# A change to a kernel

A Trainium2 kernel in raw Bass. Each change is traced through the code before it is run; then its result is given, and at the end why.

## The inputs

From the reference program:

~~~python
kernel_name = 'mk_lm_tower_d1_tok_ids512_r4_39fc0e'
~~~

The reference program's inputs, by name, type and shape:

~~~text
x: int32 [16, 128]
L0_tok_token_table: float32 [15, 128]
L0_tok_pos_table: float32 [1024, 128]
L0_tok_row_table: float32 [30, 64]
L0_tok_col_table: float32 [30, 64]
L0_tok_w_spatial: float32 [128, 128]
L0_tok_ln_gamma: float32 [128]
L0_tok_ln_beta: float32 [128]
L0_attn_W_q: float32 [128, 128]
L0_attn_W_k: float32 [128, 128]
L0_attn_W_v: float32 [128, 128]
L0_attn_W_o: float32 [128, 128]
L0_attn_ln_gamma: float32 [128]
L0_attn_ln_beta: float32 [128]
L0_ffn_g1: float32 [128, 8]
L0_ffn_g2: float32 [8, 128, 8]
L0_ffn_W1: float32 [8, 8, 128, 256]
L0_ffn_b1: float32 [8, 8, 256]
L0_ffn_W2: float32 [8, 8, 256, 128]
L0_ffn_b2: float32 [8, 8, 128]
~~~

## The kernel

This version passes the check below. Parts that the changes do not touch are left out, as marked.

~~~python
from contextlib import ExitStack
import numpy as np
import concourse.bass as bass
from concourse import mybir
F32 = mybir.dt.float32
BF16 = mybir.dt.bfloat16
I32 = mybir.dt.int32
U32 = mybir.dt.uint32
ALU = mybir.AluOpType
ACT = mybir.ActivationFunctionType
AX_X = mybir.AxisListType.X
PAD, BOS, EOS, ROW, SEP = 10, 11, 12, 13, 14
# ... lines 13 to 16 left out
BELOW_ALL = -3.0e38
def tower_kernel(nc, x, token_table, pos_table, row_table, col_table, w_spatial, tok_gamma, tok_beta,
                 W_q, W_k, W_v, W_o, attn_gamma, attn_beta, g1, g2, W1, b1, W2, b2, out):
    B, T = x.shape
    D = token_table.shape[1]
# ... lines 22 to 28 left out
    G = g1.shape[1]
    E = g2.shape[2]
    NE = G * E
    NR = 1 + G
    FF = W1.shape[3]
    FC = FF // 128
    P = 128
    N = B * T
    CH = 4
    NCH = B // CH
    PICKS = 4
    REGION = N + P
    ROWLEN = D + 4
# ... lines 42 to 47 left out
    x_rows = nc.dram_tensor("dispatched_rows", [NE * REGION + P, ROWLEN], F32, kind="Internal").ap()
    y_rows = nc.dram_tensor("expert_outputs", [N * PICKS, D], F32, kind="Internal").ap()
    with ExitStack() as ctx:
        def sb(name, shape, dt=F32):
            return ctx.enter_context(nc.sbuf_tensor(name, shape, dt))
# ... lines 53 to 73 left out
        earlier = sb("earlier", [P, P], BF16)
# ... lines 75 to 83 left out
        w_T = sb("w_T", [P, 5, P])
# ... lines 85 to 97 left out
        combine = sb("combine", [P, B, NE])
# ... lines 99 to 121 left out
        xa = take([P, CH, D])
        xaT = take([P, 2, P])
# ... lines 124 to 131 left out
        cx = take([P, 2, D])
        cxT = take([P, P])
# ... lines 134 to 149 left out
        pad_at = take([1, NE], I32)
        y_in = experts[:].rearrange("p e w -> p (e w)")[:, 0:N * PICKS].rearrange("p (c n) -> p c n", c=NCH)
        y = sb("y", [P, CH, D])
# ... lines 153 to 159 stand in the diff
        oh = [sb(f"oh{i}", [P, CH * NR, E]) for i in range(2)]
        top = [sb(f"top{i}", [P, CH * NR]) for i in range(2)]
        topi = sb("topi", [P, CH * NR])
# ... lines 163 to 172 stand in the diff
        pick_row = sb("pick_row", [P, CH, PICKS], U32)
        payload = sb("payload", [P, CH, PICKS, ROWLEN])
        ones_ne = sb("ones_ne", [P, NE])
        pad_rows = sb("pad_rows", [P, ROWLEN])
        S = [psum("S0"), psum("S1")]
        PT = [psum("PT0"), psum("PT1")]
        M0, M1, M2, M3 = psum("M0"), psum("M1"), psum("M2"), psum("M3")
        spread_bank, emb_bank = (S[0], S[1], PT[0], PT[1]), (M0, M1, M2, M3)
        x_bank, h_bank, y_bank = S, (PT, (M0, M1)), (M2, M3)
        names = {}
        def s(name):
            if name not in names:
                names[name] = sem(name)
            return names[name]
        def at(t, b):
            return t[:, b] if isinstance(b, int) else t[:, bass.ds(b, 1)].squeeze(1)
        def some(t, b, n):
            return t[:, b:b + n] if isinstance(b, int) else t[:, bass.ds(b, n)]
        def ge(eng, name, n):
            if not (isinstance(n, int) and n <= 0):
                eng.wait_ge(s(name), n)
# ... lines 194 to 197 left out
        class Steps:
            def __init__(self, eng, name, per):
                self.eng, self.sem, self.per, self.k, self.round = eng, s(name), per, 0, 0
            def start(self, r):
                assert self.k in (0, self.per), (self.k, self.per)
                self.k, self.round = 0, r
            def did(self, ins):
                ins.then_inc(self.sem, 1)
                self.k += 1
            def ready(self):
                self.eng.wait_ge(self.sem, self.round * self.per + self.k)
# ... lines 209 to 214 stand in the diff
        block = ctx.enter_context(nc.Block())
        @block.sync
        def _(sp):
            sp.wait_ge(s("ids_zero"), 1)
            for k in range(3):
                sp.dma_start(ids[32 * k:32 * k + B, :], x).then_inc(s("ids_in"), 16)
            for i, w in enumerate((w_spatial, W_q, W_k, W_v, W_o)):
# ... lines 222 to 229 left out
            sp.dma_start(g12[:, 0:G], g1).then_inc(s("g_in"), 16)
            for g in range(G):
                sp.dma_start(g12[:, G + g * E:G + (g + 1) * E], g2[g]).then_inc(s("g_in"), 16)
# ... lines 233 to 240 left out
            sp.dma_start(x_rows[NE * REGION:NE * REGION + P, :], pad_rows[:]).then_inc(s("padded_first"), 16)
            row_regs = [sp.alloc_register(f"row{r}") for r in range(RING)]
            pad_regs = [sp.alloc_register(f"pad{r}") for r in range(RING)]
            def pad(r, name):
                row = sp.snap(pad_regs[r], min_val=0, max_val=NE * REGION - P)
                sp.dma_start(x_rows[bass.ds(row, P), :], pad_rows[:]).then_inc(s(name), 16)
            def rows_in(it, r):
                row = sp.snap(row_regs[r], min_val=0, max_val=NE * REGION)
                ge(sp, f"y_stored{r}", it * 16)
                sp.dma_start(x_t[:, r, :], x_rows[bass.ds(row, P), :]).then_inc(s(f"tile_loaded{r}"), 16)
# ... lines 251 to 256 left out
            sp.wait_ge(s("dispatched"), 16 * B * PICKS)
# ... lines 258 to 275 left out
            for c in range(NCH):
                sp.dma_start(y_in[:, c, :].rearrange("p (q n) -> p q n", q=CH),
                             y_rows[c * CH * P * PICKS:(c + 1) * CH * P * PICKS, :].rearrange(
                                 "(q p j) d -> p q (j d)", j=PICKS, q=CH)).then_inc(s(f"y_in{c}"), 16)
        @block.gpsimd
        def _(pool):
# ... lines 282 to 303 left out
            for k in range(3):
                nc.gpsimd.affine_select(out=pick_seq[:], in_=pick_seq[:], compare_op=ALU.not_equal, fill=1.0,
                                        base=-32 * k, pattern=[[-1, B]], channel_multiplier=1
# ... lines 307 to 314 left out
            nc.gpsimd.affine_select(out=earlier[:], in_=ones[:], compare_op=ALU.is_gt, fill=0.0, base=0,
                                    pattern=[[1, P]], channel_multiplier=-1).then_inc(s("router_consts"), 1)
            nc.gpsimd.iota(descending[:], pattern=[[-1, E]], base=E, channel_multiplier=0,
                           allow_small_or_imprecise_dtypes=True).then_inc(s("router_consts"), 1)
            nc.gpsimd.iota(region_start[:], pattern=[[REGION, NE]], base=0, channel_multiplier=0,
                           allow_small_or_imprecise_dtypes=True).then_inc(s("router_consts"), 1)
            nc.gpsimd.iota(destination[:], pattern=[[P * PICKS, B], [1, PICKS]], base=0, channel_multiplier=PICKS
                           ).then_inc(s("router_consts"), 1)
# ... lines 323 to 329 stand in the diff
            pool.wait_ge(s("pad_zero"), 1)
            nc.gpsimd.memset(pad_rows[:, D:D + 1].bitcast(I32), N * PICKS).then_inc(s("pad_rows_ready"), 1)
            pool.wait_ge(s("embedded"), B)
# ... lines 333 to 335 left out
            def keys(b, j):
                pool.wait_ge(s("qkT"), b + 1)
                for k in range(2):
                    nc.gpsimd.tensor_tensor(k_heads[:, j % 2, 4 * k:4 * k + 4, :],
# ... lines 340 to 367 stand in the diff
                pool.reg_mov(out_tiles[k], 1)
            with pool.Fori(0, NT // RING) as it:
                for r in range(RING):
                    pool.wait_ge(s(f"y_tile{r % 2}"), out_tiles[r % 2])
                    pool.reg_add(out_tiles[r % 2], out_tiles[r % 2], 1)
                    nc.gpsimd.indirect_dma_start(
                        y_rows, bass.IndirectOffsetOnAxis(ap=x_t[:, r, D:D + 1].bitcast(U32), axis=0),
# ... lines 375 to 377 left out
        def _(pe):
            pe.wait_ge(s("ident_ready"), 1)
            pe.wait_ge(s("w_in"), 16 * 7)
            for i in range(4):
                nc.tensor.transpose(M0[:, 128 * i:128 * i + 128], w_raw[:, i, :], ident[:]).then_inc(s("wT"), 1)
            nc.tensor.transpose(M1[:, 0:128], w_raw[:, 4, :], ident[:]).then_inc(s("wT"), 1)
            nc.tensor.transpose(M2[:, 0:MAX_H], rc_raw[:, :], ident[0:MAX_H, 0:MAX_H]).then_inc(s("wT"), 1)
            pe.wait_ge(s("rcT_ready"), 2)
            pe.wait_ge(s("w_T"), 1)
            nc.tensor.matmul(M2[0:96, 0:D], rc_T[:, :], w_T[:, W_SP, :], start=True, stop=True
                             ).then_inc(s("table_proj"), 1)
            pe.wait_ge(s("seq_consts"), 3)
            for c in range(NCH):
# ... lines 391 to 394 left out
            for k in range(FC):
                nc.tensor.transpose(M3[:, 128 * k:128 * k + NE],
# ... lines 397 to 399 left out
            pe.wait_ge(s("w_T"), 5)
            pe.wait_ge(s("b1T"), FC)
            for c in range(NCH):
                pe.wait_ge(s("onehot"), c + 1)
                for q in range(CH):
                    nc.tensor.matmul(emb_bank[c][:, 128 * q:128 * q + 128], onehot[:, c * CH + q, :], table[:, :],
# ... lines 406 to 411 stand in the diff
                ge(pe, "v_heads", b)
                nc.tensor.matmul(M1[:, 0:128], w_T[:, W_Q, :], xaT[:, j % 2, :], start=True, stop=True)
                nc.tensor.matmul(M1[:, 128:256], w_T[:, W_K, :], xaT[:, j % 2, :], start=True, stop=True)
                nc.tensor.matmul(M1[:, 256:384], xaT[:, j % 2, :], w_T[:, W_V, :], start=True, stop=True
                                 ).then_inc(s("qkv_ps"), 1)
            def scores(b, j):
                pe.wait_ge(s("qkT"), b + 1)
                for k in range(2):
                    pe.wait_ge(s("k_heads"), 2 * b + k + 1)
                    ge(pe, "probs", 2 * b - 1 + k)
                    nc.tensor.matmul(S[k][:, :], qkT[:, j % 2, 0, :], k_heads[:, j % 2, 4 * k:4 * k + 4, :].rearrange(
                        "p h s -> p (h s)"), start=True, stop=True).then_inc(s(f"scores{k}"), 1)
            def probs_transpose(b, j):
                for k in range(2):
                    pe.wait_ge(s("probs"), 2 * b + k + 1)
                    ge(pe, f"probsT{k}", b)
                    for i in range(4):
                        ins = nc.tensor.transpose(PT[k][:, 128 * i:128 * i + 128], probs[:, j % 2, 4 * k + i, :],
                                                  ident[:])
                    ins.then_inc(s(f"probsT_ps{k}"), 1)
            def context(b, j):
# ... lines 433 to 439 stand in the diff
                                           v_heads[:, j % 2, h, :], probsT[:, h, :], start=True, stop=True)
                ins.then_inc(s("cT_ps"), 1)
            def context_back(b, j):
                pe.wait_ge(s("cT_heads"), b + 1)
# ... lines 444 to 454 stand in the diff
                pe.wait_ge(s("xf"), CH * (c + 1))
                for q in range(CH):
                    ins = nc.tensor.transpose(M2[:, 128 * q:128 * q + 128], xf[:, q, :], ident[:])
                ins.then_inc(s("xfT_ps"), 1)
            def router_logits(c):
                pe.wait_ge(s("g_in"), 16 * (1 + G))
                pe.wait_ge(s("xfT"), c + 1)
                for q in range(CH):
                    ins = nc.tensor.matmul(M2[:, NR * E * q:NR * E * (q + 1)], xfT[:, q, :], g12[:], start=True,
# ... lines 464 to 470 stand in the diff
                    o = M2[:, NE * q:NE * (q + 1)]
                    nc.tensor.matmul(o, ones[:], picked_before[:], start=True, stop=False)
                    for q2 in range(q):
                        nc.tensor.matmul(o, ones[:], picked[:, q2, :], start=False, stop=False)
                    ins = nc.tensor.matmul(o, earlier[:], picked[:, q, :], start=False, stop=True)
                ins.then_inc(s("rank_ps"), 1)
            def chunk(c):
                last = isinstance(c, int) and c == NCH - 1
                post = not (isinstance(c, int) and c == 0)
                for j in range(CH):
                    b = c * CH + j
                    probs_transpose(b, j)
                    if not (last and j + 2 >= CH):
# ... lines 484 to 500 stand in the diff
            x_transpose(1, 1)
            qkv(1, 1)
            chunk(0)
# ... lines 504 to 512 stand in the diff
            pe.wait_ge(s("tile_tab"), 2)
            for k in range(2):
                nc.tensor.matmul(M2[0:1, 128 * k:128 * k + 128], tile_tab[:, k:k + 1], ident[:], start=True,
                                 stop=True).then_inc(s("tab_ps"), 1)
# ... lines 517 to 526 left out
            def tile_down(it, r):
                e = pe.snap(regs[r], min_val=0, max_val=NE - 1)
                ge(pe, f"y_tile{r % 2}", it * (RING // 2) + r // 2)
                w2 = experts[:, bass.ds(e, 1), FF + FC:EW].squeeze(1).rearrange("p (c d) -> p c d", c=FC)
                for k in range(FC):
                    pe.wait_ge(s(f"hT{k}"), it * RING + r + 1)
                    ins = nc.tensor.matmul(y_bank[r % 2][:, 0:128], hT_t[:, r % 2, k, :], w2[:, k, :],
                                           start=(k == 0), stop=(k == FC - 1))
                ins.then_inc(s("y_ps"), 1)
# ... lines 536 to 541 left out
            def tiles(it, last):
# ... lines 543 to 549 left out
            pe.wait_ge(s("combine"), NCH)
            for c in range(NCH):
                ge(pe, "combT", c)
                for q in range(CH):
                    ins = nc.tensor.transpose(S[0][0:NE, 128 * q:128 * q + 128], combine[:, c * CH + q, :], ident[:])
                ins.then_inc(s("combT_ps"), 1)
                pe.wait_ge(s("combT"), c + 1)
                ge(pe, "bias_added", c)
                for q in range(CH):
                    ins = nc.tensor.matmul(S[1][:, 128 * q:128 * q + 128], combT[:, 128 * q:128 * q + 128], b2_sb[:],
                                           start=True, stop=True)
                ins.then_inc(s("bias_ps"), 1)
            pe.wait_ge(s("bias_added"), NCH)
            pe.wait_ge(s("table_ready"), 3)
            pe.wait_ge(s("experts_in"), 16 * 2 * G)
# ... lines 565 to 572 left out
        def _(act):
            act.wait_ge(s("wT"), 5)
            for i in range(5):
                src = M0[:, 128 * i:128 * i + 128] if i < 4 else M1[:, 0:128]
                nc.scalar.activation(w_T[:, i, :], src, ACT.Copy, scale=HD ** -0.5 if i == W_Q else 1.0
                                     ).then_inc(s("w_T"), 1)
            def x_copy(b, j):
                act.wait_ge(s("xaT_ps"), b + 1)
                nc.scalar.copy(xaT[:, j % 2, :], M0[:, 0:128]).then_inc(s("xaT"), 1)
            def qkv_copy(b, j):
                act.wait_ge(s("qkv_ps"), b + 1)
                nc.scalar.copy(qkT[:, j % 2, :, :].rearrange("p k t -> p (k t)"), M1[:, 0:256]).then_inc(s("qkT"), 1)
                if isinstance(b, int) and b == 0:
# ... lines 586 to 588 left out
            def exps(b, j, k):
                act.wait_ge(s("neg_max"), 2 * b + k + 1)
                for i in range(4):
                    ins = nc.scalar.activation(probs[:, j % 2, 4 * k + i, :], S[k][:, 128 * i:128 * i + 128], ACT.Exp,
                                               bias=neg_max[:, j % 2, 4 * k + i:4 * k + i + 1])
                ins.then_inc(s("probs"), 1)
            def probsT_copy(b, j):
                for k in range(2):
                    act.wait_ge(s(f"probsT_ps{k}"), b + 1)
                    ge(act, "cT_ps", b)
                    nc.scalar.copy(probsT[:, 4 * k:4 * k + 4, :].rearrange("p h t -> p (h t)"), PT[k][:, :]
                                   ).then_inc(s(f"probsT{k}"), 1)
            def context_copy(b, j):
                act.wait_ge(s("cT_ps"), b + 1)
# ... lines 603 to 609 stand in the diff
                ge(act, "y", b - CH + 1)
                nc.scalar.activation(xa[:, j, :], at(h, b), ACT.Identity, bias=some(xa_shift, b, 1),
                                     scale=some(xa_rstd, b, 1)).then_inc(s("xa"), 1)
            def attention_normed(c):
                act.wait_ge(s("y_moments"), c + 1)
                ge(act, "h1_kept", c)
                for q in range(CH):
                    nc.scalar.activation(yn[:, q, :], y[:, q, :], ACT.Identity, bias=shift[:, q:q + 1],
                                         scale=rstd[:, q:q + 1]).then_inc(s("y_norm"), 1)
            def keep_hidden(c):
                act.wait_ge(s("h1_here"), c + 1)
                nc.scalar.copy(some(h, c * CH, CH), yn[:]).then_inc(s("h1_kept"), 1)
            def hidden_normed(c):
                act.wait_ge(s("h1_moments"), c + 1)
                ge(act, "payload_copied", c * CH)
                for q in range(CH):
                    nc.scalar.activation(xf[:, q, :], yn[:, q, :], ACT.Identity, bias=shift[:, q:q + 1],
                                         scale=rstd[:, q:q + 1]).then_inc(s("xf"), 1)
            def xfT_copy(c):
# ... lines 629 to 635 stand in the diff
                    nc.scalar.copy(payload[:, q, :, 0:D], xf[:, q, :].unsqueeze(1).broadcast_to([P, PICKS, D])
                                   ).then_inc(s("payload_copied"), 1)
            def gaps(c):
                act.wait_ge(s("top_gap"), c + 1)
                nc.scalar.activation(w_pair[1][:], w_pair[1][:], ACT.Exp).then_inc(s("gap_exp"), 1)
            def chunk(c):
                last = isinstance(c, int) and c == NCH - 1
                post = not (isinstance(c, int) and c == 0)
                for j in range(CH):
                    b = c * CH + j
# ... lines 646 to 673 stand in the diff
            x_copy(0, 0)
            qkv_copy(0, 0)
            x_copy(1, 1)
            qkv_copy(1, 1)
            exps(0, 0, 0)
            exps(0, 0, 1)
            chunk(0)
# ... lines 681 to 686 stand in the diff
            xfT_copy(NCH - 1)
            gaps(NCH - 1)
            payloads(NCH - 1, range(CH))
# ... lines 690 to 692 left out
            for r in range(RING):
                row = act.snap(regs[r], min_val=0, max_val=NE * REGION - P)
                act.dma_start(x_rows[bass.ds(row, P), :], pad_rows[:]).then_inc(s("padded_third"), 16)
            for c in range(NCH):
                act.wait_ge(s("combT_ps"), c + 1)
                ge(act, "bias_ps", c)
                nc.scalar.copy(combT[:], S[0][0:NE, 0:512]).then_inc(s("combT"), 1)
            act.wait_ge(s("experts_in"), 16 * 2 * G)
            act.wait_ge(s("b1T"), FC)
            def w1_copy(r, i):
                e = act.snap(regs[r], min_val=0, max_val=NE - 1)
                if i is not None:
                    ge(act, "hT0", i - W_BUFS + 1)
# ... lines 706 to 716 left out
            def tiles(it, last):
# ... lines 718 to 737 left out
            act.wait_ge(s("stored"), 16 * NCH)
        @block.vector
        def _(dve):
# ... lines 741 to 780 left out
            V.tensor_copy(rc_T[0:HALF, 32:32 + MAX_H], M2[0:HALF, 0:MAX_H]).then_inc(s("rcT_ready"), 1)
            V.tensor_copy(rc_T[HALF:D, 64:64 + MAX_W], M2[HALF:D, 0:MAX_W]).then_inc(s("rcT_ready"), 1)
# ... lines 783 to 790 left out
            for k, most in ((1, MAX_H - 1), (2, MAX_W - 1)):
                part = slice(32 * k, 32 * k + 32)
                V.tensor_tensor(fl[k][part, :], run[k][part, 0:T], grid[part, :], ALU.mult).then_inc(s("emit"), 1)
# ... lines 794 to 807 left out
            V.tensor_copy(table[32:64, :], M2[32:64, 0:D]).then_inc(s("table_full"), 1)
            V.tensor_copy(table[64:96, :], M2[64:96, 0:D]).then_inc(s("table_full"), 1)
            dve.wait_ge(s("b1T_ps"), FC)
            for k in range(FC):
                V.tensor_copy(experts[:, :, FF + k], M3[:, 128 * k:128 * k + NE]).then_inc(s("b1T"), 1)
# ... lines 813 to 821 left out
            for c in range(NCH):
                dve.wait_ge(s("embedded"), c * CH + CH)
                V.tensor_tensor(h[:, c * CH:(c + 1) * CH, :], emb_bank[c][:, :].rearrange("p (a d) -> p a d", a=CH),
                                wide_d(pos, CH), ALU.add).then_inc(s("emb_done"), 1)
# ... lines 826 to 828 left out
            dve.wait_ge(s("emb_stats"), B)
# ... lines 830 to 832 left out
            for q in range(B):
                ins = V.tensor_scalar(h[:, q, :], h[:, q, :], mean[:, q:q + 1], rstd[:, q:q + 1], ALU.subtract,
# ... lines 835 to 837 left out
            V.tensor_tensor(h[:], h[:], wide_d(bet_t, B), ALU.add).then_inc(s("h0_here"), 1)
            dve.wait_ge(s("h0_here"), 1)
            for q in range(B):
                ins = V.bn_stats(stats[:, q, :], h[:, q, :])
            ins.then_inc(s("h0_stats"), 1)
            dve.wait_ge(s("h0_stats"), 1)
            mean_var(1, B, xa_mean[:])
            inv_std(1, B, xa_rstd[:])
            V.scalar_tensor_tensor(xa_shift[:], xa_mean[:], -1.0, xa_rstd[:], ALU.mult, ALU.mult
                                   ).then_inc(s("xa_moments"), 1)
            LN_ROUNDS = 2
            def maxima(b, j):
                for k in range(2):
                    dve.wait_ge(s(f"scores{k}"), b + 1)
                    V.tensor_reduce(neg_max[:, j % 2, 4 * k:4 * k + 4], S[k][:, :].rearrange("p (h s) -> p h s", h=4),
                                    AX_X, ALU.max, negate=True).then_inc(s("neg_max"), 1)
            def normed_context(b, j):
                heads = M3[:, 256:512].rearrange("p (h d) -> p h d", d=HG)
                dve.wait_ge(s("c_ps"), b + 1)
                V.reciprocal(row_inv[:, j % 2, :], heads[:, :, HD]).then_inc(s("row_inv"), 1)
                dve.wait_ge(s("row_inv"), b + 1)
                V.tensor_tensor(cx[:, j % 2, :].rearrange("p (h d) -> p h d", d=HD),
                                heads[:, :, 0:HD],
# ... lines 861 to 877 stand in the diff
                                       ).then_inc(s(name), 1)
            def attention_moments(c):
                dve.wait_ge(s("y_stats"), c * CH + CH)
                ge(dve, "xf", c * CH)
                mean_var(c * 2 + LN_ROUNDS, CH, mean[:, 0:CH])
                inv_std(c * 2 + LN_ROUNDS, CH, rstd[:, 0:CH], (0,))
            def attention_inv_std(c):
                inv_std(c * 2 + LN_ROUNDS, CH, rstd[:, 0:CH], (1, 2))
                for_act("y_moments")
            def hidden(c):
                dve.wait_ge(s("y_norm"), c * CH + CH)
                after.start(c)
                after.then(V.tensor_tensor(yn[:], yn[:], wide_d(gam_a, CH), ALU.mult))
                after.then(V.tensor_tensor(yn[:], yn[:], wide_d(bet_a, CH), ALU.add))
                V.tensor_tensor(yn[:], yn[:], some(h, c * CH, CH), ALU.add).then_inc(s("h1_here"), 1)
            def hidden_moments(c):
                dve.wait_ge(s("h1_here"), c + 1)
                for q in range(CH):
                    V.bn_stats(stats[:, CH + q, :], yn[:, q, :]).then_inc(s("h1_stats"), 1)
                dve.wait_ge(s("h1_stats"), c * CH + CH)
                mean_var(c * 2 + LN_ROUNDS + 1, CH, mean[:, 0:CH], CH)
            def hidden_inv_std(c):
                inv_std(c * 2 + LN_ROUNDS + 1, CH, rstd[:, 0:CH])
                for_act("h1_moments")
            RG = CH * NR
            def wide(v):
                return v.unsqueeze(2).broadcast_to([P, RG, E])
            def best(src, one_hot, value):
                route.then(V.tensor_reduce(value[:], src[:], AX_X, ALU.max))
                route.then(V.tensor_tensor(rt_a[:], src[:], wide(value[:]), ALU.is_ge))
                route.then(V.tensor_tensor(rt_b[:], rt_a[:], descending[:].unsqueeze(1).broadcast_to([P, RG, E]),
# ... lines 909 to 932 stand in the diff
                route.then(V.tensor_tensor(rt_a[:], oh[0][:], oh[1][:], ALU.add))
                times(by_tile(picked[:]), experts_of(rt_a), groups_of(rt_a)).then_inc(s("picked"), 1)
            def pair_weights(c):
                dve.wait_ge(s("rank_ps"), c + 1)
                V.tensor_tensor(slot[:], M2[:, 0:CH * NE].rearrange("p (a e) -> p a e", a=CH),
                                region_start[:].unsqueeze(1).broadcast_to([P, CH, NE]), ALU.add
                                ).then_inc(s("slot"), 1)
# ... lines 940 to 960 stand in the diff
                                            w_pair[k][:].rearrange("p (a r) -> p a r", r=NR)[:, :, 1:NR]))
                rows_of(0)
            def placing(c):
                rows_of(1)
                for k in range(2):
                    place.then(V.tensor_tensor(pg_prod[:], per_group[:],
                                               groups_of(oh[k]).unsqueeze(2).broadcast_to([P, CH, 4, G]), ALU.mult))
                    place.then(V.tensor_reduce(pick_vals[:, :, k, :], pg_prod[:], AX_X, ALU.add))
                ge(dve, "dispatched", c * (16 * CH * PICKS))
                for k in range(2):
                    V.tensor_tensor(payload[:, :, 2 * k:2 * k + 2, D + 1], pick_vals[:, :, k, 2:4],
                                    w_pair[k][:].rearrange("p (a r) -> p a r", r=NR)[:, :, 0:1].broadcast_to(
                                        [P, CH, 2]), ALU.mult).then_inc(s("payload_ready"), 1)
                V.tensor_copy(pick_row[:].rearrange("p a (k i) -> p a k i", k=2), pick_vals[:, :, :, 0:2]
# ... lines 975 to 986 stand in the diff
                for j in range(CH):
# ... lines 988 to 1015 stand in the diff
            dve.wait_ge(s("counts_ps"), 1)
            counts = picked_n[:]
            tt.then(V.tensor_copy(counts, M2[:, 448:512]))
            tt.then(V.tensor_scalar(tile_cnt_i[:], counts, float(P - 1), None, ALU.add))
            tt.then(V.tensor_scalar(tile_cnt_i[:], tile_cnt_i[:], 7, None, ALU.logical_shift_right))
            tt.then(V.tensor_copy(tile_cnt[:], tile_cnt_i[:]))
            tt.then(V.tensor_tensor_scan(tile_end[:], ones_ne[:], tile_cnt[:], 0.0, ALU.mult, ALU.add))
            tt.then(V.tensor_scalar(tile_le[:], tile_end[:], lane[:, 0:1], None, ALU.is_le))
            tt.then(V.tensor_reduce(tile_tab[:, 0:1], tile_le[:], AX_X, ALU.add))
            V.tensor_tensor(pad_at[0:1, :], counts[0:1, :], region_start[0:1, :], ALU.add
                            ).then_inc(s("table_ready"), 1)
            tt.then(V.tensor_tensor(tile_lc[:], tile_le[:], tile_cnt[:], ALU.mult))
            tt.then(V.tensor_reduce(tile_tab[:, 2:3], tile_lc[:], AX_X, ALU.add))
            tt.then(V.tensor_tensor(tile_tab[:, 3:4], lane[:], tile_tab[:, 2:3], ALU.subtract))
            tt.then(V.tensor_scalar(tile_tab[:, 3:4], tile_tab[:, 3:4], float(P), None, ALU.mult))
            tt.then(V.scalar_tensor_tensor(tile_tab[:, 1:2], tile_tab[:, 0:1], float(REGION), tile_tab[:, 3:4],
                                           ALU.mult, ALU.add))
            V.tensor_scalar(tile_tab[:, 1:2], tile_tab[:, 1:2], float(NE * REGION), None, ALU.min
                            ).then_inc(s("tile_tab"), 1)
            V.tensor_scalar(tile_tab[:, 0:1], tile_tab[:, 0:1], float(NE - 1), None, ALU.min
                            ).then_inc(s("tile_tab"), 1)
# ... lines 1037 to 1043 stand in the diff
                V.tensor_tensor(h[:, c * CH:(c + 1) * CH, :], h[:, c * CH:(c + 1) * CH, :],
                                S[1][:, :].rearrange("p (a d) -> p a d", a=CH), ALU.add).then_inc(s("bias_added"), 1)
            def xT_copy(it, r):
                dve.wait_ge(s("xT_t_ps"), it * RING + r + 1)
                V.tensor_copy(xT_t[:, r % 2, :], x_bank[r % 2][:, 0:128]).then_inc(s("xT_t"), 1)
            def relu(it, r):
                dve.wait_ge(s("h_ps1"), it * RING + r + 1)
                V.tensor_scalar(hT_t[:, r % 2, 1, :], h_bank[1][r % 2][:, 0:128],
                                w_now[:, r % W_BUFS, FF + 1:FF + 2], 0.0, ALU.add, ALU.max).then_inc(s("hT1"), 1)
            def outputs(it, r):
                ge(dve, f"y_stored{r}", it * 16)
                dve.wait_ge(s("y_ps"), it * RING + r + 1)
                V.tensor_scalar(y_t[:, r, :], y_bank[r % 2][:, 0:128], x_t[:, r, D + 1:D + 2], None, ALU.mult
                                ).then_inc(s(f"y_tile{r % 2}"), 1)
            def ahead(stage, it, r, last):
                if r < RING:
                    stage(it, r)
                elif not last:
                    stage(it + 1, r - RING)
            def tiles(it, last):
# ... lines 1064 to 1076 left out
            for c in range(NCH):
# ... lines 1078 to 1081 left out
                for j in range(PICKS):
                    ins = V.tensor_tensor(hc, hc, picks[:, :, j, :], ALU.add)
                    if j < PICKS - 1:
                        fin.then(ins)
                ins.then_inc(s("summed"), 1)
# ... lines 1087 to 1107 left out
~~~

## The check

Each version is built for the chip and then run in the instruction-level simulator with its race detector on. The run must end, and the outputs must be finite and agree with the reference within bounds. A version can fail by a data race, a semaphore race, a deadlock, NaN or inf, wrong values, a read of memory that it has not written, or a refusal by the build. The simulator fills memory that was never written with NaN and refuses most reads of bytes that still belong to an earlier tile.

## Change 1, to the kernel above

~~~diff
--- before.py
+++ after.py
@@ -153,7 +153,8 @@
         yn = sb("yn", [P, CH, D])
         xf = sb("xf", [P, CH, D])
         xfT = sb("xfT", [P, CH, P])
-        logits = sb("logits", [P, CH * NR, E])
+        comb_b = sb("comb_b", [P, CH, NE])
+        comb_g = sb("comb_g", [P, 2, CH, G])
         rt_a = sb("rt_a", [P, CH * NR, E])
         rt_b = sb("rt_b", [P, CH * NR, E])
         rest = sb("rest", [P, CH * NR, E])
@@ -163,10 +164,8 @@
         w_pair = [sb(f"w_pair{i}", [P, CH * NR]) for i in range(2)]
         picked = sb("picked", [P, CH, NE], BF16)
         picked_before = sb("picked_before", [P, NE], BF16)
-        picked_sum = sb("picked_sum", [P, NE])
         slot = sb("slot", [P, CH, NE])
         slot_oh = sb("slot_oh", [P, CH, NE])
-        slot_sum = sb("slot_sum", [P, NE])
         per_group = sb("per_group", [P, CH, 4, G])
         pg_prod = sb("pg_prod", [P, CH, 4, G])
         pick_vals = sb("pick_vals", [P, CH, 2, 4])
@@ -209,6 +208,12 @@
             def then(self, ins):
                 self.did(ins)
                 self.ready()
+        def experts_of(t):
+            return t[:].rearrange("p (a r) e -> p a r e", r=NR)[:, :, 1:NR, :]
+        def groups_of(t):
+            return t[:].rearrange("p (a r) e -> p a r e", r=NR)[:, :, 0, :]
+        def by_tile(t):
+            return t.rearrange("p a (g e) -> p a g e", e=E)
         W_SP, W_Q, W_K, W_V, W_O = range(5)
         def across(ap):
             return ap.partition_broadcast(P)
@@ -323,7 +328,6 @@
             nc.gpsimd.iota(lane[:], pattern=[[0, 1]], base=0, channel_multiplier=1,
                            allow_small_or_imprecise_dtypes=True).then_inc(s("router_consts"), 1)
             nc.gpsimd.memset(picked_before[:], 0.0).then_inc(s("router_consts"), 1)
-            nc.gpsimd.memset(picked_sum[:], 0.0).then_inc(s("router_consts"), 1)
             nc.gpsimd.memset(ones_ne[:], 1.0).then_inc(s("router_consts"), 1)
             nc.gpsimd.memset(payload[:], 0.0).then_inc(s("router_consts"), 1)
             nc.gpsimd.memset(pad_rows[:], 0.0).then_inc(s("pad_zero"), 1)
@@ -340,28 +344,60 @@
                                             qkT[:, j % 2, 1:2, :].broadcast_to([P, 4, P]),
                                             head_mask[:, 4 * k:4 * k + 4].unsqueeze(2).broadcast_to([P, 4, P]),
                                             ALU.mult).then_inc(s("k_heads"), 1)
-            def dispatch(c, tiles):
+            sums = Steps(pool, "picked_sum_steps", CH - 1)
+            comb = Steps(pool, "combine_steps", 6)
+            def add_picked(c):
+                pool.wait_ge(s("rank_ps"), c + 1)
+                sums.start(c)
+                for q in range(CH):
+                    ins = nc.gpsimd.tensor_tensor(picked_before[:], picked_before[:], picked[:, q, :], ALU.add)
+                    if q < CH - 1:
+                        sums.then(ins)
+                ins.then_inc(s("picked_all"), 1)
+            def combine_weights(c):
+                pool.wait_ge(s("pair_weights"), c + 1)
+                comb.start(c)
+                to = by_tile(combine[:, c * CH:(c + 1) * CH])
+                for k, dst in enumerate((to, by_tile(comb_b[:]))):
+                    w = w_pair[k][:].rearrange("p (a r) -> p a r", r=NR)
+                    comb.did(nc.gpsimd.tensor_tensor(dst, experts_of(oh[k]), w[:, :, 1:NR].unsqueeze(3).broadcast_to(
+                        [P, CH, G, E]), ALU.mult))
+                    comb.did(nc.gpsimd.tensor_tensor(comb_g[:, k], groups_of(oh[k]), w[:, :, 0:1].broadcast_to(
+                        [P, CH, G]), ALU.mult))
+                comb.ready()
+                comb.did(nc.gpsimd.tensor_tensor(to, to, by_tile(comb_b[:]), ALU.add))
+                comb.then(nc.gpsimd.tensor_tensor(comb_g[:, 0], comb_g[:, 0], comb_g[:, 1], ALU.add))
+                nc.gpsimd.tensor_tensor(to, to, comb_g[:, 0].unsqueeze(3).broadcast_to([P, CH, G, E]), ALU.mult
+                                        ).then_inc(s("combine"), 1)
+            def dispatch(c, rows):
                 pool.wait_ge(s("payload_copied"), CH * (c + 1))
                 pool.wait_ge(s("payload_ready"), 4 * (c + 1))
-                for q in tiles:
-                    for j in range(PICKS):
-                        nc.gpsimd.indirect_dma_start(
-                            x_rows, bass.IndirectOffsetOnAxis(ap=pick_row[:, q, j:j + 1], axis=0),
-                            payload[:, q, j, :], None).then_inc(s("dispatched"), 16)
+                for q, j in rows:
+                    nc.gpsimd.indirect_dma_start(
+                        x_rows, bass.IndirectOffsetOnAxis(ap=pick_row[:, q, j:j + 1], axis=0),
+                        payload[:, q, j, :], None).then_inc(s("dispatched"), 16)
             pool.wait_ge(s("head_mask_ready"), 1)
             keys(0, 0)
             keys(1, 1)
             with pool.Fori(0, NCH - 2) as c:
                 for j in range(CH):
                     keys(c * CH + j + 2, j)
-            for c in (NCH - 2, NCH - 1):
+            rows = [(q, j) for q in range(CH) for j in range(PICKS)]
+            for c in range(2, NCH):
                 for j in range(CH):
                     if c * CH + j + 2 < B:
                         keys(c * CH + j + 2, j)
-                    if j < 2:
-                        dispatch(c - 2, range(2 * j, 2 * j + 2))
-            dispatch(NCH - 2, range(CH))
-            dispatch(NCH - 1, range(CH))
+                    if j == 0:
+                        add_picked(c - 2)
+                        combine_weights(c - 2)
+                    if j < 3:
+                        dispatch(c - 2, (rows[0:4], rows[4:10], rows[10:])[j])
+            add_picked(NCH - 2)
+            combine_weights(NCH - 2)
+            dispatch(NCH - 2, rows)
+            add_picked(NCH - 1)
+            dispatch(NCH - 1, rows)
+            combine_weights(NCH - 1)
             out_tiles = [pool.alloc_register(f"out_tiles{k}") for k in range(2)]
             last_row = pool.to_reg(N * PICKS - 1)
             for k in range(2):
@@ -406,6 +442,7 @@
                                      start=True, stop=True).then_inc(s("embedded"), 1)
             def x_transpose(b, j):
                 pe.wait_ge(s("xa"), b + 1)
+                ge(pe, "y", b - 3)
                 nc.tensor.transpose(M0[:, 0:128], xa[:, j, :], ident[:]).then_inc(s("xaT_ps"), 1)
             def qkv(b, j):
                 pe.wait_ge(s("xaT"), b + 1)
@@ -433,7 +470,7 @@
                 pe.wait_ge(s("v_heads"), b + 1)
                 pe.wait_ge(s("probsT0"), b + 1)
                 pe.wait_ge(s("probsT1"), b + 1)
-                ge(pe, "y", b)
+                ge(pe, "cx", b)
                 for h in range(H):
                     q = HG * (h % 4)
                     ins = nc.tensor.matmul(M3[q:q + HG, 128 * (h // 4):128 * (h // 4) + 128],
@@ -444,11 +481,13 @@
                 for k in range(2):
                     ins = nc.tensor.transpose(M3[:, 256 + 128 * k:384 + 128 * k], cT_heads[:, k, :], ident[:])
                 ins.then_inc(s("c_ps"), 1)
-            def out_proj(b, j):
+            def context_out(b, j, copied):
                 pe.wait_ge(s("cx"), b + 1)
+                pe.wait_ge(s("xaT"), copied)
                 nc.tensor.transpose(M0[:, 128:256], cx[:, j % 2, :], ident[:]).then_inc(s("cxT_ps"), 1)
+            def out_proj(b):
                 pe.wait_ge(s("cxT"), b + 1)
-                nc.tensor.matmul(M3[:, 0:128], cxT[:], w_T[:, W_O, :], start=True, stop=True
+                nc.tensor.matmul(M0[:, 256:384], cxT[:], w_T[:, W_O, :], start=True, stop=True
                                  ).then_inc(s("o_ps"), 1)
             def router_rows(c):
                 ge(pe, "slot", c)
@@ -464,7 +503,7 @@
                                            stop=True)
                 ins.then_inc(s("logits_ps"), 1)
             def router_ranks(c):
-                pe.wait_ge(s("router_consts"), 9)
+                pe.wait_ge(s("router_consts"), 8)
                 pe.wait_ge(s("picked"), c + 1)
                 ge(pe, "picked_all", c)
                 for q in range(CH):
@@ -484,17 +523,20 @@
                         x_transpose(b + 2, (j + 2) % CH)
                     if not (last and j + 1 >= CH):
                         scores(b + 1, (j + 1) % CH)
+                    if not (isinstance(b, int) and b == 0):
+                        context_out(b - 1, (j - 1) % CH, b + 3 if not (last and j + 2 >= CH) else B)
                     if post and j == 2:
                         router_rows(c - 1)
                     context(b, j)
+                    if not (isinstance(b, int) and b == 0):
+                        out_proj(b - 1)
                     if post and j == 2:
                         router_logits(c - 1)
-                    if post and j == 3:
-                        router_ranks(c - 1)
                     if not (last and j + 2 >= CH):
                         qkv(b + 2, (j + 2) % CH)
                     context_back(b, j)
-                    out_proj(b, j)
+                    if post and j == 3:
+                        router_ranks(c - 1)
             x_transpose(0, 0)
             qkv(0, 0)
             scores(0, 0)
@@ -504,9 +546,12 @@
             with pe.Fori(1, NCH - 1) as c:
                 chunk(c)
             chunk(NCH - 1)
+            context_out(B - 1, CH - 1, B)
+            out_proj(B - 1)
             router_rows(NCH - 1)
             router_logits(NCH - 1)
             router_ranks(NCH - 1)
+            pe.wait_ge(s("slot"), NCH)
             pe.wait_ge(s("picked_all"), NCH)
             nc.tensor.matmul(M2[:, 448:512], ones[:], picked_before[:], start=True, stop=True
                              ).then_inc(s("counts_ps"), 1)
@@ -603,7 +648,7 @@
                 ge(act, "c_ps", b)
                 nc.scalar.copy(cT_heads[:, :, :].rearrange("p k t -> p (k t)"), M3[:, 0:256]
                                ).then_inc(s("cT_heads"), 1)
-            def cxT_copy(b, j):
+            def cxT_copy(b):
                 act.wait_ge(s("cxT_ps"), b + 1)
                 nc.scalar.copy(cxT[:], M0[:, 128:256]).then_inc(s("cxT"), 1)
             def normed_in(b, j):
@@ -629,7 +674,7 @@
                 act.wait_ge(s("xfT_ps"), c + 1)
                 nc.scalar.copy(xfT[:].rearrange("p q t -> p (q t)"), M2[:, :]).then_inc(s("xfT"), 1)
             def payloads(c, tiles):
-                act.wait_ge(s("router_consts"), 9)
+                act.wait_ge(s("router_consts"), 8)
                 act.wait_ge(s("xf"), CH * (c + 1))
                 ge(act, "dispatched", c * (16 * CH * PICKS))
                 for q in tiles:
@@ -646,28 +691,29 @@
                     probsT_copy(b, j)
                     if not (last and j + 2 >= CH):
                         x_copy(b + 2, (j + 2) % CH)
+                    if not (isinstance(b, int) and b == 0):
+                        cxT_copy(b - 1)
                     if post and j == 2:
                         xfT_copy(c - 1)
+                    if not (last and j + 1 >= CH):
+                        exps(b + 1, (j + 1) % CH, 0)
                     context_copy(b, j)
                     if not (last and j + 2 >= CH):
                         qkv_copy(b + 2, (j + 2) % CH)
-                    if not (last and j + 1 >= CH):
-                        exps(b + 1, (j + 1) % CH, 0)
-                    cxT_copy(b, j)
-                    if post and j == 0:
-                        attention_normed(c - 1)
                     if not (last and j + 1 >= CH):
                         exps(b + 1, (j + 1) % CH, 1)
                     if not (last and j + 3 >= CH):
                         normed_in(b + 3, (j + 3) % CH)
                     if post:
+                        if j == 0:
+                            attention_normed(c - 1)
                         if j == 1:
                             keep_hidden(c - 1)
                             hidden_normed(c - 1)
                         if j == 2:
                             gaps(c - 1)
-                        if j >= 2:
-                            payloads(c - 1, range(2 * j - 4, 2 * j - 2))
+                        if j == 3:
+                            payloads(c - 1, range(CH))
             act.wait_ge(s("xa_moments"), 1)
             for b in range(3):
                 normed_in(b, b)
@@ -681,6 +727,7 @@
             with act.Fori(1, NCH - 1) as c:
                 chunk(c)
             chunk(NCH - 1)
+            cxT_copy(B - 1)
             attention_normed(NCH - 1)
             keep_hidden(NCH - 1)
             hidden_normed(NCH - 1)
@@ -861,17 +908,14 @@
                                 row_inv[:, j % 2, :].unsqueeze(2).broadcast_to([P, H, HD]), ALU.mult
                                 ).then_inc(s("cx"), 1)
             def residual(b, j):
-                if j == 0:
-                    ge(dve, "y_norm", b - CH + 1)
-                elif j == 1:
-                    ge(dve, "y_norm", b - 1)
+                ge(dve, "y_norm", b - CH + 1)
                 dve.wait_ge(s("o_ps"), b + 1)
-                V.tensor_tensor(y[:, j, :], M3[:, 0:128], xa[:, j, :], ALU.add).then_inc(s("y"), 1)
+                V.tensor_tensor(y[:, j, :], M0[:, 256:384], xa[:, j, :], ALU.add).then_inc(s("y"), 1)
             def residual_stats(b, j):
                 dve.wait_ge(s("y"), b + 1)
                 V.bn_stats(stats[:, j, :], y[:, j, :]).then_inc(s("y_stats"), 1)
             after = Steps(dve, "after_attention_steps", 2)
-            route = Steps(dve, "router_steps", 18)
+            route = Steps(dve, "router_steps", 14)
             place = Steps(dve, "place_steps", 10)
             def for_act(name):
                 V.scalar_tensor_tensor(shift[:], mean[:, 0:CH], -1.0, rstd[:, 0:CH], ALU.mult, ALU.mult
@@ -909,24 +953,17 @@
                                            ALU.mult))
                 route.then(V.tensor_reduce(topi[:], rt_b[:], AX_X, ALU.max))
                 route.then(V.tensor_tensor(one_hot[:], rt_b[:], wide(topi[:]), ALU.is_equal))
-            def experts_of(t):
-                return t[:].rearrange("p (a r) e -> p a r e", r=NR)[:, :, 1:NR, :]
-            def groups_of(t):
-                return t[:].rearrange("p (a r) e -> p a r e", r=NR)[:, :, 0, :]
-            def by_tile(t):
-                return t.rearrange("p a (g e) -> p a g e", e=E)
             def times(dst, experts, groups):
                 ins = V.tensor_tensor(dst, experts, groups.unsqueeze(3).broadcast_to([P, CH, G, E]), ALU.mult)
                 return ins
-            def take_logits(c):
+            def first_picks(c):
+                dve.wait_ge(s("router_consts"), 8)
                 dve.wait_ge(s("logits_ps"), c + 1)
-                V.tensor_copy(logits[:].rearrange("p r e -> p (r e)"), M2[:, 0:RG * E]).then_inc(s("logits"), 1)
-            def first_picks(c):
-                dve.wait_ge(s("router_consts"), 9)
-                dve.wait_ge(s("logits"), c + 1)
+                ge(dve, "combine", c)
                 route.start(c)
+                logits = M2[:, 0:RG * E].rearrange("p (r e) -> p r e", e=E)
                 best(logits, oh[0], top[0])
-                route.then(V.scalar_tensor_tensor(rest[:], oh[0][:], BELOW_ALL, logits[:], ALU.mult, ALU.add))
+                route.then(V.scalar_tensor_tensor(rest[:], oh[0][:], BELOW_ALL, logits, ALU.mult, ALU.add))
             def second_picks(c):
                 best(rest, oh[1], top[1])
                 V.tensor_tensor(w_pair[1][:], top[1][:], top[0][:], ALU.subtract).then_inc(s("top_gap"), 1)
@@ -940,21 +977,13 @@
                 dve.wait_ge(s("gap_exp"), c + 1)
                 route.then(V.tensor_scalar(w_pair[0][:], w_pair[1][:], 1.0, None, ALU.add))
                 route.then(V.reciprocal(w_pair[0][:], w_pair[0][:]))
-                route.then(V.tensor_tensor(w_pair[1][:], w_pair[1][:], w_pair[0][:], ALU.mult))
-            def combine_weights(c):
-                route.then(V.tensor_tensor(rest[:], oh[0][:], wide(w_pair[0][:]), ALU.mult))
-                route.then(V.tensor_tensor(rt_b[:], oh[1][:], wide(w_pair[1][:]), ALU.mult))
-                route.then(V.tensor_tensor(rt_b[:], rest[:], rt_b[:], ALU.add))
-                times(by_tile(some(combine, c * CH, CH)), experts_of(rt_b), groups_of(rt_b)).then_inc(s("combine"), 1)
-                dve.wait_ge(s("combine"), c + 1)
+                V.tensor_tensor(w_pair[1][:], w_pair[1][:], w_pair[0][:], ALU.mult).then_inc(s("pair_weights"), 1)
             def rows_of(k):
-                for q in range(CH):
-                    ins = V.tensor_tensor(by_tile(slot_oh[:])[:, q], experts_of(oh[k])[:, q], by_tile(slot[:])[:, q],
-                                          ALU.mult)
-                place.then(ins)
+                place.then(V.tensor_tensor(by_tile(slot_oh[:]), experts_of(oh[k]), by_tile(slot[:]), ALU.mult))
                 place.then(V.tensor_reduce(per_group[:, :, k, :], by_tile(slot_oh[:]), AX_X, ALU.add))
             def first_rows(c):
                 dve.wait_ge(s("slot"), c + 1)
+                dve.wait_ge(s("pair_weights"), c + 1)
                 place.start(c)
                 for k in range(2):
                     place.did(V.tensor_copy(per_group[:, :, 2 + k, :],
@@ -975,12 +1004,6 @@
                               ).then_inc(s("payload_ready"), 1)
                 V.tensor_copy(payload[:, :, :, D:D + 1].bitcast(I32).squeeze(3), some(destination, c * CH, CH)
                               ).then_inc(s("payload_ready"), 1)
-                V.tensor_reduce(slot_sum[:], picked[:].rearrange("p a e -> p e a"), AX_X, ALU.add
-                                ).then_inc(s("picked_red"), 1)
-                dve.wait_ge(s("picked_red"), c + 1)
-                V.tensor_tensor(picked_sum[:], picked_sum[:], slot_sum[:], ALU.add).then_inc(s("picked_acc"), 1)
-                dve.wait_ge(s("picked_acc"), c + 1)
-                V.tensor_copy(picked_before[:], picked_sum[:]).then_inc(s("picked_all"), 1)
             def chunk(c):
                 last = isinstance(c, int) and c == NCH - 1
                 post = not (isinstance(c, int) and c == 0)
@@ -988,28 +1011,33 @@
                     b = c * CH + j
                     if not (last and j + 1 >= CH):
                         maxima(b + 1, (j + 1) % CH)
+                    if post and j == 3:
+                        pair_weights(c - 1)
+                    if not (isinstance(b, int) and b == 0):
+                        residual(b - 1, (j - 1) % CH)
+                        residual_stats(b - 1, (j - 1) % CH)
                     if post:
-                        (attention_moments, hidden, take_logits, pair_weights)[j](c - 1)
+                        (attention_moments, hidden, first_picks, first_rows)[j](c - 1)
                     normed_context(b, j)
                     if post:
-                        (attention_inv_std, hidden_moments, first_picks, first_rows)[j](c - 1)
-                    residual(b, j)
-                    residual_stats(b, j)
-                    if post and j == 1:
-                        hidden_inv_std(c - 1)
-                    if post and j == 2:
-                        second_picks(c - 1)
-                    if post and j == 3:
-                        placing(c - 1)
-                        combine_weights(c - 1)
+                        if j == 0:
+                            attention_inv_std(c - 1)
+                        if j == 1:
+                            hidden_moments(c - 1)
+                            hidden_inv_std(c - 1)
+                        if j == 2:
+                            second_picks(c - 1)
+                        if j == 3:
+                            placing(c - 1)
             maxima(0, 0)
             chunk(0)
             with dve.Fori(1, NCH - 1) as c:
                 chunk(c)
             chunk(NCH - 1)
+            residual(B - 1, CH - 1)
+            residual_stats(B - 1, CH - 1)
             last_c = NCH - 1
-            for stage in (attention_moments, attention_inv_std, hidden, hidden_moments, hidden_inv_std, take_logits,
-                          first_picks, second_picks, pair_weights, first_rows, placing):
+            for stage in (attention_moments, attention_inv_std, hidden, hidden_moments, hidden_inv_std, first_picks, second_picks, pair_weights, first_rows, placing):
                 stage(last_c)
             tt = Steps(dve, "tile_table_steps", 12)
             tt.start(0)
@@ -1037,7 +1065,6 @@
             dve.wait_ge(s("tab_ps"), 2)
             V.tensor_copy(tab_e[0:1, :], M2[0:1, 0:128]).then_inc(s("table_ready"), 1)
             V.tensor_copy(tab_r[0:1, :], M2[0:1, 128:256]).then_inc(s("table_ready"), 1)
-            combine_weights(last_c)
             for c in range(NCH):
                 dve.wait_ge(s("bias_ps"), c + 1)
                 dve.wait_ge(s("h1_kept"), c + 1)
~~~

### Trace

1. The hunks in diff order.
- Buffers: `logits`, `picked_sum`, `slot_sum` go; `comb_b` [P,CH,NE] and `comb_g` [P,2,CH,G] come.
- `experts_of`, `groups_of`, `by_tile` move to the outer scope.
- Pool: one memset goes; new `add_picked` and `combine_weights`; `dispatch` takes (q, j) rows in groups of 4, 6 and 6.
- PE: `x_transpose` waits on `y`; `context` waits on `cx` instead of `y`; `out_proj` splits into `context_out` and `out_proj`, one b late, output moved from M3 to `M0[:, 256:384]`; `router_ranks` goes after `context_back`; `router_consts` 9 becomes 8; a `slot` wait precedes the counts matmul.
- ACT: `cxT_copy` one b late; `exps(.., 0)` before `context_copy`; all payloads at j=3.
- DVE: late `residual` reading M0; `first_picks` reads M2 directly; route has 14 steps; combine and picked sums leave; the stages are rearranged.

2. Step counts. `best` has 5 `then`. `first_picks` gives 6, `second_picks` brings 11, the `rt_a` sum 12, and `pair_weights` has two left: 14, as declared. Place: 2 did + 2, then 2 + 4 = 10. `comb`: four did, one did, one then = 6. `sums`: 3 = CH-1. No `start` assertion trips.

3. `router_consts`: earlier, descending, region_start, destination, lane, picked_before, ones_ne, payload make 8. The three printed waits say 8. This closes.

4. Space and shapes. `groups_of` yields E entries used as G, and NE is 64 by `M2[:, 448:512]`, so G = E = 8 and NR = 9. Removed bytes are 1152+256+256 = 1664, added 1024+256 = 1280. The footprint falls. M2 columns read are 288, within a bank. The Pool operands are all SBUF, with a partition and at most three free dims.

5. Does M0 now collide? The Trainium skill's PSUM page makes any two engines on one bank and quadrant at once an error, disjoint columns included. Iteration b:
- PE `x_transpose(b+2)` waits `y` >= b-1, so `residual(b-2)` has finished its read. `cxT_copy(b-2)` finished before `out_proj(b-2)`.
- `context_out(b-1)` waits `xaT` >= b+3, so `x_copy(b+2)` is finished.
- `out_proj(b-1)` waits `cxT` >= b, so ACT has left the bank.
- DVE `residual(b-1)` waits `o_ps` >= b; the next PE write is `x_transpose(b+3)`, waiting `y` >= b.
First trips: b=0 has no context_out; `x_transpose(3)` at b=1 follows `qkv(2)`, which waited `xaT` >= 3; at b=2 `x_transpose(4)` waits `y` >= 1. Middle trip b=6: `x_transpose(8)` waits y >= 5, that is residual(4).
Last trips have no x_transpose: at b=14, can `context_out(13)` write M0 during `residual(12)`? It waits `cx` >= 14; DVE does `residual(12)`, then `residual_stats(12)` with its wait `y` >= 13, then `normed_context(13)`. The read is finished. The same holds for b=15 and the tail.

6. M3. `context(b)` waits `cx` >= b, so DVE's head reads for b-1 ended before PE writes the bank. ACT's `context_copy(b-1)` ended before `context_back(b-1)`, which waits `cT_heads`. Nothing else uses M3 here now.

7. M2. PE writes xf transposes after `slot` >= c, ACT copies them, and `router_logits` waits `xfT`. DVE reads the logits in place up to the `rest` step. The next M2 writer, `router_ranks`, waits `picked` >= c+1, which is issued after `route.then` waits covering all those reads. At the end the counts matmul waits `slot` >= 4. The logits stay undisturbed. Each DVE instruction has one PSUM tensor, so the two-PSUM-input rule holds.

8. `residual` at j=0 is `residual(b-1, 3)`: y[:,3], xa[:,3]. The wait `y_norm` >= b-CH+1 is 1 for b=4, when q=0 of chunk 0 has been normalised. `normed_in(b+3)` overwrites the xa slot of b-1 and waits `y` >= b. `cx` slot (b-1)%2 is rewritten at `normed_context(b+1)` after `c_ps` >= b+2, past context_out(b-1) on PE, whose matmuls complete in order. `attention_moments` waits `y_stats` >= 4c, just supplied by residual_stats(4c-1).

9. Pool data hazards. `add_picked(c)` waits `rank_ps` >= c+1: PE has read `picked_before`, and PE itself waited `picked_all` >= c, so the previous sum has landed. Each q step waits. Counts stay <= 16, exact in bf16. Can DVE overwrite `picked` or `oh` early? `ge(dve, "combine", c)` precedes `oh[0]` writes; that increment sits on a Pool instruction after `add_picked`. Each Q7 core reaches it only after its own share of the adds, and completion needs all eight cores, so the reads are finished.
`comb_g[:, 0]` is read by the last multiply and rewritten next round; that round waits `pair_weights` >= c+2, which DVE gives only after `combine` >= c+1. This closes. `comb.ready()` waits for 4 before the adds, and the final multiply waits for 6.
Values: experts times row weight summed over k, times group weight summed over k; the same product as before.

10. Deadlock through Pool's delayed sums? Pool does keys to b=9, keys(10), add_picked(0), combine(0), dispatch 4 rows, keys(11), 6 rows, keys(12), 6 rows, keys(13), keys(14), add_picked(1), combine(1).
- DVE b=6 asks combine >= 0; b=10 asks combine >= 1. keys(10) needs `qkT` 11, from ACT b=8; rank_ps 1 from PE b=7; pair_weights 1 from DVE b=7. All are earlier.
- PE b=11 asks picked_all >= 1: given before keys(11).
- DVE and ACT b=11 ask dispatched >= 256: the last rows follow keys(12), needing ACT b=10. Available.
- DVE b=14 asks combine >= 2: after keys(14), needing ACT b=12. Available. At b=15 dispatched >= 512 follows keys(15), needing ACT b=13.
- Tail: first_picks(3) asks combine >= 3; Pool needs rank_ps 3 and pair_weights 3 from b=15. `placing(3)` asks 768, from dispatch(2), whose payloads come at b=15. add_picked(3) needs rank_ps 4, which PE gives after picked_all >= 3.

11. Deadlock inside j=3? DVE's `pair_weights` waits `rank_ps` before `residual(b-1)`. PE reaches `router_ranks` after x_transpose(b+2) (y >= b-1, DVE b-1), context_out(b-1) (cx >= b, DVE b-1), and context_back(b), which needs ACT's exps(b+1,0), fed by maxima(b+1), issued before pair_weights. No printed wait points forward. At j=2, `first_picks` waits `logits_ps`; PE's router_logits needs xfT, and out_proj(b-1) needs ACT's cxT copy. No cycle appears.

12. Payload and pairs. `payloads` waits `dispatched`; `first_rows` waits `pair_weights` for w_pair[1]; `w_pair` is rewritten only after `combine`. ACT's early `exps(b+1,0)` writes a probs slot last read by probs_transpose(b-1), already signalled through probsT_ps. Whether left-out lines still name a dropped buffer or count cannot be read.

13. The riskiest new access is the DVE read of `M0[:, 256:384]` beside PE and ACT use of M0. It closes by `ge(pe, "y", b - 3)` and, in the last two tiles, by `pe.wait_ge(s("cx"), b + 1)`. No fault was found in the printed lines; the forecast is that the version passes.

Verdict before the run: it passes the check (chance of passing: 83 in 100).

### Result

The version passed the check.

## Why change 1 passed

A near version failed with a data race:

~~~text
PsumBankConflict: PSUM bank conflict (core 0): PE WRITE(M2) and the earlier DVE READ(M2) both use PSUM bank 6, partitions 0-31, and nothing orders them: the earlier instruction is DVE instruction #498 and engine PE is only synchronized with DVE instructions through #497.
Prior Instruction I-4712 : DVE TensorTensor wait:S[rank_ps]>=4 out=[dt.float32@slot_set:[[256, 128], [1, 256]]] in=[dt.float32@M2_set:[[512, 128], [1, 256]], dt.float32@region_start_set:[[64, 128], [0, 4], [1, 64]]] op=AluOpType.add  update:S[slot]++1
[cut]
~~~

From that version to this one:

~~~diff
--- before.py
+++ after.py
@@ -552,4 +552,5 @@
             router_logits(NCH - 1)
             router_ranks(NCH - 1)
+            pe.wait_ge(s("slot"), NCH)
             pe.wait_ge(s("picked_all"), NCH)
             nc.tensor.matmul(M2[:, 448:512], ones[:], picked_before[:], start=True, stop=True
~~~

The easiest place to break was the counts matmul, `nc.tensor.matmul(M2[:, 448:512], ...)`. In the kernel before the change `picked_all` came from DVE at the end of `placing`, after `dve.wait_ge(s("slot"), c + 1)`. PE's wait for it therefore also covered the DVE read of M2 in the `slot` add.

The change moves `picked_all` to Pool's `add_picked`, which needs only `rank_ps`. That same `rank_ps` releases DVE's `slot` add, so the two run unordered. For the earlier chunks `ge(pe, "slot", c)` in `router_rows` guards the next M2 write; for the last chunk `pe.wait_ge(s("slot"), NCH)` does.

The near version lacks only that line. Its message names the DVE add with `wait:S[rank_ps]>=4` and `update:S[slot]++1` as instruction #498, while PE knew DVE only through #497, likely the instruction that increments `picked`. The PE write is likely the counts matmul, since it is the M2 write directly after the missing wait. Columns 448-511 and 0-255 are disjoint, but the Trainium skill's PSUM page makes bank and quadrant the unit of collision, as the message does with bank 6, partitions 0-31.

On a chip. No chip run of this version is shown, and a pass in the simulator leaves that open.

The trace in hindsight. The forecast was right. Step 7 holds the deciding line: "At the end the counts matmul waits `slot` >= 4". It closes the M2 question with it, but speaks of the logits and never says that moving `picked_all` to Pool removed the old order, so the reason is only half given. Step 13 ranks the M0 read as the riskiest; the one run near this version broke at M2. The recounts agree: 14 router steps, 10 place steps, 6 combine steps, 1664 bytes removed against 1280 added, and the `dispatched` thresholds 256, 512 and 768. Step 12 left open whether left-out lines still name a dropped buffer or count; the pass settles that for the build and the simulator.

To carry over. When a semaphore's increment moves to another engine, list what its old position also ordered, and check each PSUM read on the old engine against the next write to that bank, including the write after the last loop trip.
